# A change to a kernel

A Trainium2 kernel in raw Bass. Each change is traced through the code before it is run; then its result is given, and at the end why.

## The inputs

The reference program's inputs, by name, type and shape:

~~~text
x: float32 [4096, 256]
adj: float32 [4096, 4096]
L0_gnn_W: float32 [256, 256]
L0_gnn_b: float32 [256]
L1_gnn_W_sa: float32 [256, 256]
L1_gnn_a_sa: float32 [1, 512]
L1_gnn_W_gcnb: float32 [256, 256]
L1_gnn_b_gcnb: float32 [256]
L1_gnn_Wa: float32 [1, 512]
L1_gnn_ba: float32 [1]
L1_gnn_Wb: float32 [1, 512]
L1_gnn_bb: float32 [1]
~~~

## The kernel

This version passes the check below. Parts that the changes do not touch are left out, as marked.

~~~python
from contextlib import ExitStack
import numpy as np
import concourse.bass as bass
from concourse import mybir
ALU = mybir.AluOpType
ACT = mybir.ActivationFunctionType
AX = mybir.AxisListType.X
F32, F16, F8 = mybir.dt.float32, mybir.dt.float16, mybir.dt.float8e4
U8, U32 = mybir.dt.uint8, mybir.dt.uint32
RMAX = bass.bass_isa.ReduceOp.max
RADD = bass.bass_isa.ReduceOp.add
P = 128
N = 4096
D = 256
T = N // P
# ... lines 16 to 34 left out
NP = T // 2
# ... lines 36 to 49 left out
PROD = ("M3", "M4", "M1", "M6", "M2", "M5", "M7")
NPROD = len(PROD)
# ... lines 52 to 76 left out
def build(nc, x, adj, W0, b0, Wsa, asa, Wg, bg, Wa, ba, Wb, bb, out):
# ... lines 78 to 90 left out
    fa4 = at("fa4", [P, NP, 4, ROW], F16, O_X)
    zf = at("zf", [P, T, ROW], F32, O_Z)
    zz = at("zz", [P, NP, 4 * ROW], F16, O_Z)
    dd = at("dd", [P, NP, 8 * ROW], U8, O_Z)
# ... lines 95 to 129 left out
    slrow = area("slrow", [T, P], F32)
# ... lines 131 to 140 left out
    ident = area("ident", [P, P], F32)
# ... lines 142 to 145 left out
    sc = area("sc", [P, 40], F32)
    area = Area(O_PERS, O_PERS + KD * 2 * WC * 2 + KD * D * 4)
    lc = area("lc", [P, 4, P + 2], F32)
    s52 = area("s52", [P, 2, P + 2], F32)
    t134 = area("t134", [P, P], F32)
    col = iter(range(40))
    column = lambda n=1: (lambda a: slice(a[0], a[-1] + 1))([next(col) for _ in range(n)])
    XM, BAB = column(len(XCUT) - 1), column(2)
    XMX, XALL, XG, SX, K64 = (column() for _ in range(5))
    TMP, WMX, WN, AL, IAL, WS = (column() for _ in range(6))
    HINVA, EXS, QSC, QB = (column() for _ in range(4))
    NM, NMAX, WZ, MH = (column() for _ in range(4))
    MH2 = column(2)
    BN, MV, VE, RS, DEG, REC = (
        slice(0, 6), slice(6, 8), slice(8, 9), slice(9, 10), slice(10, 11), slice(11, 12))
    small = iter(range(48))
    pair = lambda n=2: (lambda a: slice(a[0], a[-1] + 1))([next(small) for _ in range(n)])
    ATT, TH, EXT, BN2, MV2 = (pair(4), pair(4)), pair(4), pair(4), pair(12), pair(4)
    D2, RE2, CE, VE2, RS2, SH2 = (pair() for _ in range(6))
    two = lambda part, n: sc1[:, part].rearrange("p (a b) -> p a b", b=n)
    a8d = nc.dram_tensor("a8_scratch", [NPAN, P, T, PW], U8)
    x1d = nc.dram_tensor("x1_scratch", [N, D], F32)
    sld = nc.dram_tensor("sl_scratch", [N], F32)
    sl0d = nc.dram_tensor("sl0_scratch", [2 * PW], F32)
    hd = nc.dram_tensor("h_scratch", [P, T, 2 * ROW], F16)
    with ExitStack() as ctx:
        ps = ctx.enter_context(nc.psum_tensor("ps", [P, 8, 512], F32))
        block_sem = lambda name: ctx.enter_context(nc.semaphore(name))
        S = {}
        for name in (
            "wts_in", "w0_in", "wsq_ready", "wsum_ready", "wnorm_ready", "alpha_pow",
            "const_ready", "xmax_part", "xmax_all", "wabs_ready", "wz_all", "sx_ready", "cast_act", "cast_dve",
            "xt_done", "xt_ready", "z_done", "zf_act", "zf_dve", "yhi_ready", "ylo_ready", "acc_done", "zb_ready",
            "r_ready", "stat_ready", "rstd_ready",
# ... lines 180 to 186 stand in the diff
            "gates_ready", "tanh_ready", "gated_ready", "attend_done",
            "sigmoid_ready", "ystat_ready", "yrstd_ready", "yshift_ready", "out_ready", "dve_step", "pool_step",
            "passed_pe", "passed_dve", "passed_act", "passed_sp", "passed_pool", "x1r_used",
        ):
            S[name] = block_sem(name)
        several = lambda name, n: [block_sem(f"{name}{c}") for c in range(n)]
        x_in, strip_in = several("x_in", len(XCUT) - 1), several("strip_in", RING)
        codes_out, x1_out = several("codes_out", SLOTS), several("x1_out", X1RING)
        panel_in, slb_in, h_out = (several(name, 2) for name in ("panel_in", "slb_in", "h_out"))
        fb_in, x1r_in, out_sent = several("fb_in", NCH), block_sem("x1r_in"), block_sem("out_sent")
        XTP = lambda t: ps[:, 4 + t % 2, 0:D]
        ZP = lambda t: ps[:, 6 + t % 2, 0:D]
        ACC = lambda n: ps[:, n % PT, 0:YC]
        U = lambda n: ps[:, n % PT, 0:D]
        BG = lambda n: ps[:, 4 + n % 2, 0:WG]
        BH, BT = ps[:, 6, 0:D], ps[:, 7, 0:D]
        FIRST_52 = (4, 7)
        PH = lambda b: ps[:, 4 + b, :]
        halves = lambda a: a[:].rearrange("p e c -> p (e c)")[:, 2:2 * P + 2].rearrange("p (a b) -> p a b", b=P)
        x_view = x.rearrange("(t p) d -> p t d", p=P)
        adj_view = adj.rearrange("(j p) c -> p j c", p=P)
        on_act = lambda s: s % 2 == 0
        def casts_until(s):
            mine = sum(on_act(i) for i in range(s + 1))
            return mine, s + 1 - mine
        def z_is_copied(eng, t):
            eng.wait_ge(*((S["zf_act"], t + 1) if t < ZACT else (S["zf_dve"], t + 1 - ZACT)))
        def g_sums(eng, p):
            eng.wait_ge(S["g_ready"], 2 * p + 2)
            eng.tensor_tensor(gb[:, 2, :], gb[:, 0, :], gb[:, 1, :], ALU.add)
            eng.tensor_tensor(fs[:, 0, :], gb[:, 0, H1], gb[:, 1, H2], ALU.subtract)
# ... lines 218 to 227 left out
        DIFF_ORDER = (0, 2, 1, 3, 4)
        def gate(eng, sem, value, passed):
            eng.wait_ge(sem, value)
            eng.sem_inc(S[passed], 1)
        block = ctx.enter_context(nc.Block())
        @block.sync
        def _(sp):
# ... lines 235 to 273 left out
            for m in range(2):
                sp.dma_start(pan[:, m], a8d[m]).then_inc(panel_in[m], 16)
# ... lines 276 to 291 left out
            sp.wait_ge(S["slrow_ready"], 1)
            sp.dma_start(sld.rearrange("(t p) -> t p", p=P), slrow[:]).then_inc(S["sl_out"], 16)
# ... lines 294 to 297 left out
            sp.wait_ge(S["sl_out"], 16)
            for c in range(SLOTS):
                sp.wait_ge(codes_out[c], 32 * len(range(c, NQ, SLOTS)))
            def sp_panel(s, m):
                gate(sp, S["masked"], s * NCH + NCH, "passed_sp")
                gate(sp, S["prod_done"], s * NPROD + NPROD, "passed_sp")
                sp.dma_start(pan[:, m], a8d[s + 2]).then_inc(panel_in[m], 16)
# ... lines 305 to 323 left out
        @block.gpsimd
        def _(pool):
            pool.memset(ident[:], 0.0).then_inc(S["pool_step"], 1)
            pool.wait_ge(S["pool_step"], 1)
            pool.affine_select(out=ident[:], in_=ident[:], compare_op=ALU.not_equal, fill=1.0, base=0,
                               pattern=[[-1, P]], channel_multiplier=1).then_inc(S["const_ready"], 1)
            pool.wait_ge(S["const_ready"], 2)
            pool.wait_ge(S["wabs_ready"], 1)
            pool.partition_all_reduce(wabs[:, 1, :], wabs[:, 0, :], P, RADD).then_inc(S["wz_all"], 1)
            pool.wait_ge(S["xmax_part"], 1)
            pool.partition_all_reduce(sc[:, XALL], sc[:, XMX], P, RMAX).then_inc(S["xmax_all"], 1)
            pool.wait_ge(S["wsq_ready"], 1)
            pool.partition_all_reduce(wsum[:], wsq[:, 1, :], P, RADD).then_inc(S["wsum_ready"], 1)
            pool.wait_ge(S["wnorm_ready"], 1)
            pool.tensor_tensor(sc[:, WN], sc[:, WMX], sc[:, MH], ALU.pow).then_inc(S["alpha_pow"], 1)
            pool.wait_ge(S["wts_in"], 16 * (WTS - 1))
            def z_with_bias(n):
                if n >= 2:
                    pool.wait_ge(S["r_ready"], n - 1)
                z_is_copied(pool, n)
                pool.tensor_tensor(zb[:, n % 2, :], zf[:, n, 0:D], b0b[:], ALU.add).then_inc(S["zb_ready"], 1)
            for n in range(2):
                z_with_bias(n)
            for n in range(T):
                ln = lnst[:, n % 2, :]
                pool.wait_ge(S["stat_ready"], n + 1)
                pool.tensor_tensor(ln[:, RS], ln[:, VE], sc[:, MH], ALU.pow).then_inc(S["rstd_ready"], 1)
                if n + 2 < T:
                    z_with_bias(n + 2)
                if n == 3:
# ... lines 354 to 361 stand in the diff
                                   ).then_inc(S["bias_ready"], 1)
            def pool_rstd(s):
                gate(pool, S["ystat_ready"], s + 1, "passed_pool")
                pool.tensor_tensor(sc1[:, RS2], sc1[:, VE2], sc[:, MH2], ALU.pow).then_inc(S["yrstd_ready"], 1)
                gate(pool, S["yrstd_ready"], s + 1, "passed_pool")
                for e in range(2):
                    c = SH2.start + e
                    p_ = pool.tensor_scalar(sc1[:, c:c + 1], sc1[:, RS2.start + e:RS2.start + e + 1],
                                            two(MV2, 2)[:, e, 0:1], -1.0, ALU.mult, ALU.mult)
                p_.then_inc(S["yshift_ready"], 1)
            pool_bias(0)
            with pool.Fori(0, NPAN // 2 - 1) as k:
                for i in range(2):
                    pool_bias(k * 2 + (i + 1))
                    pool_rstd(k * 2 + i)
            pool_bias(NPAN - 1)
            pool_rstd(NPAN - 2)
            for e in range(2):
                one = lambda part: sc1[:, part.start + e:part.start + e + 1]
                pool.wait_ge(S["ystat_ready"], NPAN + e)
                pool.tensor_tensor(one(RS2), one(VE2), sc[:, MH], ALU.pow).then_inc(S["yrstd_ready"], 1)
                pool.wait_ge(S["yrstd_ready"], NPAN + e)
                pool.tensor_scalar(one(SH2), one(RS2), two(MV2, 2)[:, e, 0:1], -1.0, ALU.mult, ALU.mult
                                   ).then_inc(S["yshift_ready"], 1)
        def cast_waits(eng, s):
            qq = s // GS
            eng.wait_ge(strip_in[s % RING], 16 * (s // RING + 1))
            if qq >= SLOTS:
                eng.wait_ge(S["acc_done"], PT * (qq - SLOTS + 1))
                eng.wait_ge(codes_out[qq % SLOTS], 32 * (qq // SLOTS))
# ... lines 392 to 400 left out
        def _(act):
# ... lines 402 to 438 left out
            def proj_copies(n):
# ... lines 440 to 453 left out
                act.activation(gb[:, n % 2, :], BG(n)[:, 0:GC], ACT.Copy, scale=GSC).then_inc(S["g_ready"], 1)
# ... lines 455 to 494 left out
            def exp_chunk(s, slot, c, nth=0, first=False, behind={}):
                if not first:
                    gate(act, S["elow_ready"], s * NCH + c + 1 - ER, "passed_act")
                    if c == 0:
                        gate(act, slb_in[slot], nth * 16, "passed_act")
                for jj in range(CH):
                    jb = c * CH + jj
                    if jj in behind:
                        behind[jj](0)
                    e_ = act.activation(ec[:, c % ER, jj, :], slb[:, slot, :], ACT.Exp, scale=-(1 - SLOPE),
                                        bias=nsb[:, jb:jb + 1])
                e_.then_inc(S["exp_done"], 1)
            def high_chunk(s, c, first=False):
                if not first:
                    gate(act, S["echunk_done"], s * NCH + c + 1 - NCH, "passed_act")
                gate(act, S["masked"], s * NCH + c + 1, "passed_act")
                act.activation(em[:, c, 0], ec[:, c % ER], ACT.Copy, scale=MU / EDGE_VAL
                               ).then_inc(S["ehigh_ready"], 1)
            def gates(s, m):
                gate(act, S["ext_ready"], s + 1, "passed_act")
# ... lines 515 to 519 left out
                gate(act, S["tanh_ready"], s * 4 + 4, "passed_act")
                act.activation(sc1[:, ATT[m]], sc1[:, TH], ACT.Copy, scale=0.5, bias=0.5).then_inc(S["gates_ready"], 1)
            def gated(s, m, first=False):
                gate(act, S["gates_ready"], s + 1, "passed_act")
                gate(act, S["bias_ready"], s + 1, "passed_act")
                if not first:
                    gate(act, S["attend_done"], s, "passed_act")
                for e in range(2):
                    a_ = act.activation(wb[:, e, :], w[:, e, :], ACT.Copy, scale=two(ATT[m], 2)[:, 1, e:e + 1])
                a_.then_inc(S["gated_ready"], 1)
            def sigmoid(s):
                gate(act, S["attend_done"], s + 1, "passed_act")
                act.activation(sg[:], sg[:], ACT.Tanh, scale=sc[:, HINVA]).then_inc(S["sigmoid_ready"], 1)
            def norm(s, first=False):
                gate(act, S["yshift_ready"], s + 1, "passed_act")
                if not first:
                    gate(act, out_sent, s * 16, "passed_act")
                for e in range(2):
                    c, b = RS2.start + e, SH2.start + e
                    a_ = act.activation(ot[:, e, :], sg[:, e, :], ACT.Identity, scale=sc1[:, c:c + 1],
                                        bias=sc1[:, b:b + 1])
                a_.then_inc(S["out_ready"], 1)
            def low_m34(u):
                gate(act, S["prod_done"], u * NPROD + 2, "passed_act")
                act.copy(lc[:, 0:2, :], ps[:, 0:2, P + 2:2 * P + 4]).then_inc(S["low_m34"], 1)
            def low_m1(u):
                gate(act, S["prod_done"], u * NPROD + 3, "passed_act")
                act.copy(lc[:, 2, 0:P], ps[:, 2, P:2 * P]).then_inc(S["low_m1"], 1)
            def low_m52(u, first=False):
                gate(act, S["prod_done"], u * NPROD + 6, "passed_act")
                gate(act, S["mid_read"], u * 2 + 1, "passed_act")
                if first:
                    for i, bank in enumerate(FIRST_52):
                        a_ = act.copy(lc[:, i, :], ps[:, bank, P + 2:2 * P + 4])
# ... lines 554 to 561 stand in the diff
                n = 1 - m
                exp_chunk(s + 1, n, 0, nth)
                high_chunk(s, 2)
                if not ramp:
                    norm(s - 2, second)
                    low_m52(s)
                high_chunk(s, 3)
                if not ramp:
                    low_m67(s)
                gates(s, m)
                exp_chunk(s + 1, n, 1)
                if ramp:
                    low_m34(s + 1)
                high_chunk(s + 1, 0)
                exp_chunk(s + 1, n, 2)
                if not ramp:
                    low_m34(s + 1)
                exp_chunk(s + 1, n, 3)
                high_chunk(s + 1, 1)
                sigmoid(s - 1)
                gated(s, m)
# ... lines 583 to 602 stand in the diff
                act.wait_ge(x1_out[j], 16 * T // X1RING)
            act.wait_ge(S["proj_done"], T)
            exp_chunk(0, 0, 3, first=True)
            gates(0, 0)
            gated(0, 0, first=True)
            high_chunk(0, 2, True)
            high_chunk(0, 3, True)
            low_m52(1)
            exp_chunk(1, 1, 0, 1)
            exp_chunk(1, 1, 1)
            high_chunk(1, 0)
            low_m67(1)
            exp_chunk(1, 1, 2)
            high_chunk(1, 1)
            exp_chunk(1, 1, 3)
            act_step(1, 1, 2, ramp=True)
            act_step(2, 0, 2, second=True)
            with act.Fori(1, NPAN // 2 - 1) as k:
                act_step(k * 2 + 1, 1, k + 2)
                act_step(k * 2 + 2, 0, k + 2)
            high_chunk(NPAN - 1, 2)
            norm(NPAN - 3)
            low_m52(NPAN - 1)
            high_chunk(NPAN - 1, 3)
            low_m67(NPAN - 1)
            gates(NPAN - 1, 1)
            sigmoid(NPAN - 2)
            gated(NPAN - 1, 1)
            norm(NPAN - 2)
            for e in range(2):
                act.wait_ge(S["attend_done"], NPAN + e)
# ... lines 634 to 641 left out
        def _(dve):
# ... lines 643 to 667 left out
            def z_scale():
                dve.wait_ge(S["wz_all"], 1)
                st.then(dve.tensor_reduce(sc[:, WZ], wabs[:, 1, :], AX, ALU.max))
# ... lines 671 to 695 left out
            def weight_norm():
                dve.wait_ge(S["wsum_ready"], 1)
                st.then(dve.tensor_reduce(sc[:, TMP], wsum[:], AX, ALU.max))
# ... lines 699 to 724 left out
            dve.tensor_reduce(sc[:, XMX], sc[:, XM], AX, ALU.max).then_inc(S["xmax_part"], 1)
# ... lines 726 to 740 left out
            def forms_lo(p):
                dve.wait_ge(S["ghi_ready"], p + 1)
                dve.tensor_tensor(fa4[:, p, 0:2, P + 2:2 * P + 4], gb[:, 0:3:2, 0:P + 2], fa4[:, p, 0:2, 0:P + 2],
                                  ALU.subtract)
                dve.tensor_tensor(fa4[:, p, 2:4, P + 2:2 * P + 4], gb[:, 1:3, P:GC], fa4[:, p, 2:4, 0:P + 2],
                                  ALU.subtract)
                z = zz[:, p, 0:3 * D].rearrange("p (a b) -> p a b", b=D)
                dve.tensor_tensor(z[:, :, P:D], fs[:], z[:, :, 0:P], ALU.subtract).then_inc(S["forms_ready"], 1)
            def h_lo(n):
                t, h = n, h_place(n)
                dve.wait_ge(S["hhi_ready"], n + 1)
                dve.scalar_tensor_tensor(out=h[:, 1, D:HC], in0=q[:, t:t + 1], scalar=KAPPA, in1=h[:, 0, D:HC],
                                         op0=ALU.mult, op1=ALU.subtract)
                dve.scalar_tensor_tensor(out=h[:, 1, 0:D], in0=BH, scalar=qa[:, t:t + 1],
                                         in1=h[:, 0, 0:D], op0=ALU.mult, op1=ALU.subtract
                                         ).then_inc(S["hlo_ready"], 1)
            def difference(slot, op, p0=0, p1=NP):
                o, a, b = differences(slot, op, p0, p1)
                return dve.scalar_tensor_tensor(out=o, in0=b, scalar=0x7f7f7f7f, in1=a, op0=ALU.bitwise_and,
                                                op1=ALU.bitwise_xor)
# ... lines 761 to 765 left out
            def degree(n):
# ... lines 767 to 770 left out
                st.then(dve.tensor_scalar(ln[:, DEG], ps[:, n % PT, D:YC], 1.0 / EDGE_VAL, 1.0, ALU.mult, ALU.max))
# ... lines 772 to 815 left out
            h_lo(0)
# ... lines 817 to 820 left out
            h_lo(1)
            x1t_lo(2)
            normalize(3)
            forms_lo(0)
            cast(1)
            h_lo(2)
# ... lines 827 to 829 left out
            h_lo(3)
            normalize(4)
            cast(1)
            for n in range(PT + 2, T + 3):
                more = n // PT + 1 < NQ and n < T
                if n - 1 < T:
                    degree(n - 1)
                if n == T + 2:
                    dve.wait_ge(S["ex_ready"], T)
                    dve.tensor_scalar(nsr[:], ex[:, :, 3], -1.0, None, ALU.mult).then_inc(S["nsr_ready"], 1)
                    dve.wait_ge(S["nsr_ready"], 1)
                    dve.tensor_reduce(sc[:, NM], nsr[:], AX, ALU.max).then_inc(S["nsr_max"], 1)
                    dve.tensor_copy(slc[:], ex[:, :, 2]).then_inc(S["sl_ready"], 1)
                if PT + 2 < n < T + 2:
                    h_lo(n - 3)
                if n - 1 < T:
                    residual(n - 1)
                if n - 2 < T:
                    x1t_lo(n - 2)
                if n - 1 < T:
                    stats(n - 1)
                if n % 2 == 0 and n < T + 2:
                    forms_lo((n - 3) // 2)
                if more:
                    cast(1)
                if n - 1 < T:
                    normalize(n - 1)
                if more:
                    cast(1)
                if T - 2 <= n <= T:
                    if n == T - 2:
                        dve.wait_ge(panel_in[0], 16)
                    for op in (DIFF_ORDER[0:2], DIFF_ORDER[2:4], DIFF_ORDER[4:])[n - T + 2]:
                        difference(0, op, 0, NP - 2).then_inc(S["diff_ready"], 1)
# ... lines 864 to 884 stand in the diff
                st.sync()
                st.then(dve.tensor_scalar(ta[:], ta[:], 0.0, 1 - SLOPE, ALU.max, ALU.mult))
                st.sync()
                dve.tensor_tensor(tb[:], tb[:], ta[:], ALU.add).then_inc(S["arg_ready"], 1)
            def denominators():
                dve.wait_ge(S["rr_ready"], 1)
                dve.tensor_scalar(epsr[:], rr[:], EPS * MU * KAPPA, 1e-30, ALU.mult, ALU.max
                                  ).then_inc(S["epsr_ready"], 1)
            def mask_chunk(s, slot, c):
                gate(dve, S["exp_done"], s * NCH + c + 1, "passed_dve")
                dve.scalar_tensor_tensor(out=ec[:, c % ER], in0=ec[:, c % ER], scalar=1.0,
                                         in1=pan[:, slot, c * CH:(c + 1) * CH, :].bitcast(F8), op0=ALU.min,
                                         op1=ALU.mult).then_inc(S["masked"], 1)
            def low_chunk(s, c):
                gate(dve, S["ehigh_ready"], s * NCH + c + 1, "passed_dve")
                dve.scalar_tensor_tensor(out=em[:, c, 1], in0=ec[:, c % ER], scalar=MU / EDGE_VAL, in1=em[:, c, 0],
                                         op0=ALU.mult, op1=ALU.subtract).then_inc(S["elow_ready"], 1)
            def some_differences(u, slot, ops, done=NPROD):
                gate(dve, S["prod_done"], (u - 1) * NPROD + done, "passed_dve")
                for op in ops:
                    difference(slot, op).then_inc(S["diff_ready"], 1)
            def middle(u):
                gate(dve, S["low_m34"], u + 1, "passed_dve")
                dve.tensor_tensor(m34[:], ps[:, 0:2, 0:P + 2], lc[:, 0:2, :], ALU.add).then_inc(S["mid_read"], 1)
                gate(dve, S["mid_read"], u * 2 + 1, "passed_dve")
                st.then(dve.tensor_tensor(t134[:], halves(m34)[:, 0, :], halves(m34)[:, 1, :], ALU.add))
            def middle_m1(u):
                gate(dve, S["low_m1"], u + 1, "passed_dve")
                st.sync()
# ... lines 914 to 921 stand in the diff
                        s_ = dve.tensor_tensor(s52[:, i, :], ps[:, bank, 0:P + 2], lc[:, i, :], ALU.add)
# ... lines 923 to 928 stand in the diff
                for e, c in ((0, 0), (1, P)):
# ... lines 930 to 943 stand in the diff
                gate(dve, S["echunk_done"], s * NCH + NCH, "passed_dve")
                if first:
                    dve.wait_ge(S["epsr_ready"], 1)
                st.then(dve.tensor_tensor(sc1[:, D2], h[:, :, D], epsr[:, tiles], ALU.add))
                st.sync()
                st.then(dve.reciprocal(sc1[:, RE2], sc1[:, D2]))
                gate(dve, S["gated_ready"], s + 1, "passed_dve")
                st.sync()
                st.then(dve.scalar_tensor_tensor(out=sc1[:, CE], in0=sc1[:, RE2], scalar=KAPPA * EDGE_VAL / 2,
                                                 in1=two(ATT[m], 2)[:, 0, :], op0=ALU.mult, op1=ALU.mult))
                if not first:
                    gate(dve, S["out_ready"], s, "passed_dve")
                st.sync()
                for e in range(2):
                    d_ = dve.scalar_tensor_tensor(out=sg[:, e, :], in0=h[:, e, 0:D],
                                                  scalar=sc1[:, CE.start + e:CE.start + e + 1], in1=wb[:, e, :],
                                                  op0=ALU.mult, op1=ALU.add)
                d_.then_inc(S["attend_done"], 1)
            def statistics(s):
                gate(dve, S["sigmoid_ready"], s + 1, "passed_dve")
                gate(dve, x1r_in, s * 16 + 16, "passed_dve")
                dve.scalar_tensor_tensor(out=sg[:], in0=sg[:], scalar=0.5, in1=x1r[:], op0=ALU.mult, op1=ALU.add
                                         ).then_inc(S["x1r_used"], 1)
                gate(dve, S["x1r_used"], s + 1, "passed_dve")
                for e in range(2):
                    st.then(dve.bn_stats(two(BN2, 6)[:, e, :], sg[:, e, :]))
                gate(dve, S["dve_step"], st.n + st.base, "passed_dve")
                for e in range(2):
                    st.then(dve.bn_aggr(two(MV2, 2)[:, e, :], two(BN2, 6)[:, e, :]))
                st.sync()
                dve.tensor_scalar(sc1[:, VE2], two(MV2, 2)[:, :, 1], EPS, None, ALU.add
                                  ).then_inc(S["ystat_ready"], 1)
            def attend_tile(s, m, e):
                one = lambda part: sc1[:, part.start + e:part.start + e + 1]
                h = ps[:, 4 + 2 * m + e, :]
# ... lines 979 to 992 left out
                dve.wait_ge(x1r_in, s * 16 + 16)
                st.then(dve.scalar_tensor_tensor(out=sg[:, e, :], in0=sg[:, e, :], scalar=0.5, in1=x1r[:, e, :],
                                                 op0=ALU.mult, op1=ALU.add))
                st.sync()
                st.then(dve.bn_stats(two(BN2, 6)[:, e, :], sg[:, e, :]))
                st.sync()
                st.then(dve.bn_aggr(two(MV2, 2)[:, e, :], two(BN2, 6)[:, e, :]))
                st.sync()
                dve.tensor_scalar(one(VE2), two(MV2, 2)[:, e, 1:2], EPS, None, ALU.add).then_inc(S["ystat_ready"], 1)
            def dve_step(s, m, nth, ramp=False):
                n = 1 - m
                gate(dve, panel_in[n], nth * 16, "passed_dve")
                mask_chunk(s + 1, n, 0)
                low_chunk(s, 3)
                if not ramp:
                    sums_67(s)
                    some_differences(s + 1, n, DIFF_ORDER)
                mask_chunk(s + 1, n, 1)
                low_chunk(s + 1, 0)
                if ramp:
                    middle(s + 1)
                attend(s - 1, n, ramp)
                mask_chunk(s + 1, n, 2)
                if not ramp:
                    middle(s + 1)
                low_chunk(s + 1, 1)
                middle_m1(s + 1)
                statistics(s - 1)
                mask_chunk(s + 1, n, 3)
                low_chunk(s + 1, 2)
# ... lines 1023 to 1039 stand in the diff
            mask_chunk(0, 0, 3)
            low_chunk(0, 2)
            middle_m1(1)
            denominators()
            low_chunk(0, 3)
            mask_chunk(1, 1, 0)
            sums_52(1)
            low_chunk(1, 0)
            mask_chunk(1, 1, 1)
            sums_67(1)
            mask_chunk(1, 1, 2)
            low_chunk(1, 1)
            dve.wait_ge(panel_in[0], 32)
            some_differences(2, 0, DIFF_ORDER)
            mask_chunk(1, 1, 3)
            low_chunk(1, 2)
            dve_step(1, 1, 2, ramp=True)
            dve_step(2, 0, 2)
            n0, per_pair = st.n, 2 * 11
            with dve.Fori(1, NPAN // 2 - 1) as k:
                st.n, st.base = n0, k * per_pair - per_pair
                dve_step(k * 2 + 1, 1, k + 2)
                dve_step(k * 2 + 2, 0, k + 2)
                assert st.n - n0 == per_pair, st.n - n0
            st.n, st.base = n0 + (NPAN // 2 - 2) * per_pair, 0
            low_chunk(NPAN - 1, 3)
            sums_67(NPAN - 1)
            attend(NPAN - 2, 0)
            statistics(NPAN - 2)
            for e in range(2):
                attend_tile(NPAN - 1, 1, e)
        @block.tensor
        def _(pe):
            pe.wait_ge(S["const_ready"], 2)
            for _ in range(WARM):
                pe.transpose(ps[:, 4, 0:P], ident[:], ident[:])
            def xt_step(t):
# ... lines 1077 to 1080 left out
                for k in range(KD):
                    mm = pe.transpose(XTP(t)[:, k * P:(k + 1) * P], xs[:, t, k * P:(k + 1) * P], ident[:])
# ... lines 1083 to 1112 left out
            def t_step(n):
# ... lines 1114 to 1118 left out
                for k in range(KD):
                    mm = pe.transpose(BT[:, k * P:(k + 1) * P], x1[:, n % X1RING, k * P:(k + 1) * P], ident[:])
                mm.then_inc(S["x1t_done"], 1)
            def p_step(n):
# ... lines 1123 to 1127 left out
                if n >= 2:
                    pe.wait_ge(S["g_ready"], n - 1)
# ... lines 1130 to 1166 left out
            def product(slot, name, p0=0, p1=NP, bank=None):
                if bank is None:
                    bank = {"M3": 0, "M5": 0, "M4": 1, "M2": 1, "M1": 2, "M7": 2, "M6": 3}[name]
                side = {"M2": 0, "M4": 1, "M5": 2, "M3": 3, "M1": 0, "M6": 1, "M7": 2}[name]
                diff = {"M1": 0, "M2": 1, "M6": 2, "M5": 3, "M7": 4}
                for p in range(p0, p1):
                    if name == "M3":
                        a = pan[:, slot, 2 * p, 0:P]
                    elif name == "M4":
                        a = pan[:, slot, 2 * p + 1, P:2 * P]
                    else:
                        d0 = 12 * P + diff[name] * P
                        a = dd[:, p, d0:d0 + P]
                    if name in ("M2", "M3", "M4", "M5"):
                        g, c = fa4[:, p, side, 0:2 * P + 4], P + 2
                    else:
                        g, c = zz[:, p, side * D:(side + 1) * D], P
                    mm = pe.matmul(ps[:, bank, 0:2 * c], a.bitcast(F8), g, start=(p == 0), stop=(p == NP - 1))
                if p1 == NP:
                    mm.then_inc(S["prod_done"], 1)
            early = NP - 2
            pe.wait_ge(panel_in[0], 16)
            pe.wait_ge(S["forms_ready"], early)
            pe.wait_ge(S["stat_ready"], T - 3)
            product(0, "M3", 0, early)
            t_step(T - 2)
            pe.wait_ge(S["stat_ready"], T - 2)
            product(0, "M4", 0, early)
            p_step(T - 2)
            pe.wait_ge(S["stat_ready"], T - 1)
            pe.wait_ge(S["diff_ready"], 1)
            product(0, "M1", 0, early)
            pe.wait_ge(S["forms_ready"], NP - 1)
            product(0, "M3", early, NP - 1)
            product(0, "M4", early, NP - 1)
            t_step(T - 1)
            pe.wait_ge(S["stat_ready"], T)
            pe.wait_ge(S["diff_ready"], 2)
            product(0, "M6", 0, early)
            p_step(T - 1)
# ... lines 1207 to 1214 stand in the diff
            product(0, "M3", NP - 1, NP)
            product(0, "M4", NP - 1, NP)
            pe.wait_ge(S["diff_ready"], NDIFF + 1)
            product(0, "M1", early, NP)
            pe.wait_ge(S["diff_ready"], NDIFF + 2)
            product(0, "M6", early, NP)
# ... lines 1221 to 1228 stand in the diff
                    for e_part, h_part in ((0, 0), (0, 1), (1, 0)):
                        mm = pe.matmul(PH(2 * m + e)[:, 0:HC], em[:, c, e_part, i, e * P:(e + 1) * P],
                                       fb[:, jb, h_part, 0:HC], start=(jb == 0 and e_part + h_part == 0),
                                       stop=(jb == T - 1 and e_part == 1))
                return mm
            def e_chunk(s, m, c):
                gate(pe, S["elow_ready"], s * NCH + c + 1, "passed_pe")
                e_half(m, c, 0)
                e_half(m, c, 1).then_inc(S["echunk_done"], 1)
            def free_products(s, m, nth):
                gate(pe, S["m52_read"], s + 1, "passed_pe")
                gate(pe, panel_in[1 - m], nth * 16, "passed_pe")
                product(1 - m, "M3")
                product(1 - m, "M4")
            def outer_products(s, m):
                gate(pe, S["m67_read"], s + 1, "passed_pe")
                gate(pe, S["diff_ready"], s * NDIFF + (2 * NDIFF + 1), "passed_pe")
                product(1 - m, "M1")
                gate(pe, S["diff_ready"], s * NDIFF + (2 * NDIFF + 2), "passed_pe")
                product(1 - m, "M6")
            def onto_products(s, m):
                gate(pe, S["mid_read"], s * 2 + 3, "passed_pe")
                gate(pe, S["diff_ready"], s * NDIFF + 3 * NDIFF, "passed_pe")
                product(1 - m, "M2")
                product(1 - m, "M5")
            def last_product(s, m):
                gate(pe, S["mid_read"], s * 2 + 4, "passed_pe")
                product(1 - m, "M7")
            def pe_step(s, m, nth):
                gate(pe, S["attend_done"], s - 1, "passed_pe")
                e_chunk(s, m, 0)
                free_products(s, m, nth)
                e_chunk(s, m, 1)
                outer_products(s, m)
                e_chunk(s, m, 2)
# ... lines 1264 to 1279 stand in the diff
            outer_products(1, 1)
            e_chunk(1, 1, 2)
            onto_products(1, 1)
            e_chunk(1, 1, 3)
            last_product(1, 1)
            with pe.Fori(1, NPAN // 2 - 1) as k:
                pe_step(k * 2, 0, k + 1)
                pe_step(k * 2 + 1, 1, k + 2)
            pe_step(NPAN - 2, 0, NPAN // 2)
            pe.wait_ge(S["attend_done"], NPAN - 2)
            for e in range(2):
                for c in range(NCH):
                    if e == 0:
                        pe.wait_ge(S["elow_ready"], (NPAN - 1) * NCH + c + 1)
                    mm = e_half(1, c, e)
                mm.then_inc(S["tile_done"], 1)
_INS = ['x', 'adj', 'L0_gnn_W', 'L0_gnn_b', 'L1_gnn_W_sa', 'L1_gnn_a_sa', 'L1_gnn_W_gcnb', 'L1_gnn_b_gcnb',
        'L1_gnn_Wa', 'L1_gnn_ba', 'L1_gnn_Wb', 'L1_gnn_bb']
def kernel(**inputs):
    import numpy as _np
    import concourse.bacc as _bacc
    from concourse import mybir as _mybir
    from concourse.bass_utils import run_bass_kernel_spmd as _run
    nc = _bacc.Bacc("TRN2", target_bir_lowering=False, num_devices=1)
    arrays, args = {}, []
    for name in _INS:
        a = _np.ascontiguousarray(inputs[name])
        arrays[f"in_{name}_dram"] = a
        args.append(nc.dram_tensor(f"in_{name}_dram", a.shape, _mybir.dt.from_np(a.dtype), kind="ExternalInput").ap())
    o = nc.dram_tensor("out_0_dram", (N, D), _mybir.dt.float32, kind="ExternalOutput").ap()
    build(nc, *args, o)
    r = _run(nc, [arrays], core_ids=[0])
    return r.results[0]["out_0_dram"]
~~~

## The check

Each version is built for the chip and then run in the instruction-level simulator with its race detector on. The run must end, and the outputs must be finite and agree with the reference within bounds. A version can fail by a data race, a semaphore race, a deadlock, NaN or inf, wrong values, a read of memory that it has not written, or a refusal by the build. The simulator fills memory that was never written with NaN and refuses most reads of bytes that still belong to an earlier tile.

## Change 1, to the kernel above

~~~diff
--- before.py
+++ after.py
@@ -180,7 +180,7 @@
             "x1_ready", "x1t_done", "x1t_ready", "x1t_lo_ready", "wps_ready", "proj_done",
             "g_ready", "gsum_ready", "ghi_ready", "forms_ready",
             "q_ready", "qa_ready", "hhi_ready", "hlo_ready", "nsr_ready",
-            "nsr_max", "nmax_ready", "arg_ready", "rr_ready", "sl_ready", "slt_done", "slrow_ready", "sl_out",
+            "nsr_max", "nmt_done", "nmax_ready", "arg_ready", "rr_ready", "sl_ready", "slt_done", "slrow_ready", "sl_out",
             "sl0_out", "ex_ready", "alpha_ready", "slb_ready", "masked", "exp_done", "ehigh_ready", "elow_ready",
             "diff_ready", "prod_done", "low_m34", "low_m1", "low_m52", "low_m67", "mid_read", "m52_read", "m67_read",
             "comb_ready", "ext_ready", "bias_ready", "echunk_done", "tile_done", "epsr_ready",
@@ -354,8 +354,6 @@
                     g_sums(pool, 0)
                 if n >= 4 and n % 2 == 0:
                     g_sums(pool, (n - 2) // 2)
-            pool.wait_ge(S["nsr_max"], 1)
-            pool.partition_all_reduce(sc[:, NMAX], sc[:, NM], P, RMAX).then_inc(S["nmax_ready"], 1)
             def pool_bias(s):
                 gate(pool, S["comb_ready"], s + 1, "passed_pool")
                 pool.tensor_tensor(w[:], w[:], bgb[:].unsqueeze(1).broadcast_to([P, 2, D]), ALU.add
@@ -554,8 +552,8 @@
                 else:
                     a_ = act.copy(lc[:, 0:2, :], ps[:, 0:2, P + 2:2 * P + 4])
                 a_.then_inc(S["low_m52"], 1)
-            def low_m67(u):
-                gate(act, S["prod_done"], u * NPROD + NPROD, "passed_act")
+            def low_m67(u, first=False):
+                gate(act, S["prod_done"], u * NPROD + NPROD + first, "passed_act")
                 gate(act, S["mid_read"], u * 2 + 2, "passed_act")
                 act.copy(lc[:, 2:4, 0:P], ps[:, 2:4, P:2 * P]).then_inc(S["low_m67"], 1)
             def act_step(s, m, nth, ramp=False, second=False):
@@ -583,20 +581,18 @@
                 low_m1(s + 1)
             for sem, n in zip(("cast_act", "cast_dve"), casts_until(NSTRIP - 1)):
                 act.wait_ge(S[sem], n)
-            low_m34(0)
-            low_m1(0)
             act.wait_ge(S["slb_ready"], 2)
-            exp_chunk(0, 0, 0, first=True)
-            exp_chunk(0, 0, 1, first=True, behind={6: lambda u: low_m52(u, first=True)})
+            exp_chunk(0, 0, 0, first=True, behind={4: low_m34, 5: low_m1, 7: lambda u: low_m52(u, first=True)})
+            exp_chunk(0, 0, 1, first=True, behind={6: lambda u: low_m67(u, first=True)})
             act.wait_ge(S["acc_done"], T)
             for j in range(SLOTS):
                 act.wait_ge(codes_out[j], 32 * len(range(j, NQ, SLOTS)))
             high_chunk(0, 0, True)
-            low_m67(0)
+            act.wait_ge(S["m52_read"], 1)
+            low_m34(1)
             act.wait_ge(S["arg_ready"], 1)
             act.activation(rr[:], tb[:], ACT.Exp).then_inc(S["rr_ready"], 1)
             high_chunk(0, 1, True)
-            low_m34(1)
             exp_chunk(0, 0, 2, first=True)
             low_m1(1)
             for j in range(X1RING):
@@ -864,21 +860,24 @@
             assert next(todo, None) is None
             g_sums(dve, NP - 1)
             dve.tensor_scalar(nsb[:], ex[:, :, 3], -(1 - SLOPE), None, ALU.mult).then_inc(S["slb_ready"], 1)
-            forms_lo(NP - 1)
-            for op in DIFF_ORDER:
-                difference(0, op, NP - 2, NP).then_inc(S["diff_ready"], 1)
+            dve.wait_ge(S["nmt_done"], 1)
+            dve.tensor_reduce(sc[:, NMAX], ps[:, 5, P:2 * P], AX, ALU.max).then_inc(S["nmax_ready"], 1)
             for m in range(2):
                 dve.wait_ge(slb_in[m], 16)
             dve.wait_ge(S["nmax_ready"], 1)
             dve.tensor_scalar(slb[:], slb[:], sc[:, NMAX], None, ALU.min).then_inc(S["slb_ready"], 1)
+            forms_lo(NP - 1)
+            for op in DIFF_ORDER:
+                difference(0, op, NP - 2, NP).then_inc(S["diff_ready"], 1)
+            def row_ends():
+                h_lo(T - 1)
+                dve.wait_ge(S["slt_done"], 1)
+                dve.tensor_scalar(slrow[:], ps[0:T, 5, 0:P], sc[0:T, NMAX], None, ALU.min
+                                  ).then_inc(S["slrow_ready"], 1)
             def row_factors():
-                h_lo(T - 1)
                 for c in range(2):
                     st.then(dve.tensor_scalar(rab[:, :, c], ex[:, :, c], sc[:, BAB.start + c:BAB.start + c + 1], 0.5,
                                               ALU.add, ALU.mult))
-                dve.wait_ge(S["slt_done"], 1)
-                dve.tensor_scalar(slrow[:], ps[0:T, 5, 0:P], sc[0:T, NMAX], None, ALU.min
-                                  ).then_inc(S["slrow_ready"], 1)
                 dve.wait_ge(S["sl_ready"], 1)
                 st.then(dve.tensor_scalar(ta[:], slc[:], sc[:, NMAX], None, ALU.subtract))
                 st.then(dve.tensor_scalar(tb[:], slc[:], SLOPE, sc[:, QB], ALU.mult, ALU.add))
@@ -914,8 +913,7 @@
                 st.then(dve.tensor_tensor(t134[:], lc[:, 2, 0:P], t134[:], ALU.add))
                 st.sync()
                 dve.tensor_tensor(t134[:], ps[:, 2, 0:P], t134[:], ALU.add).then_inc(S["mid_read"], 1)
-            def sums_52(u, first=False):
-                wq = w[:].rearrange("p e (h c) -> p (e h) c", c=P)
+            def read_52(u, first=False):
                 gate(dve, S["low_m52"], u + 1, "passed_dve")
                 if first:
                     for i, bank in enumerate(FIRST_52):
@@ -923,6 +921,8 @@
                 else:
                     s_ = dve.tensor_tensor(s52[:], ps[:, 0:2, 0:P + 2], lc[:, 0:2, :], ALU.add)
                 s_.then_inc(S["m52_read"], 1)
+            def add_52(u, first=False):
+                wq = w[:].rearrange("p e (h c) -> p (e h) c", c=P)
                 if not first:
                     gate(dve, S["gated_ready"], u, "passed_dve")
                 gate(dve, S["m52_read"], u + 1, "passed_dve")
@@ -930,14 +930,21 @@
                     e_ = dve.tensor_tensor(two(EXT, 2)[:, e, :], s52[:, e, c:c + 2], m34[:, e, c:c + 2], ALU.add)
                 e_.then_inc(S["ext_ready"], 1)
                 st.then(dve.tensor_tensor(wq[:, 1:3, :], halves(s52), halves(m34), ALU.add))
-            def sums_67(u):
-                wq = w[:].rearrange("p e (h c) -> p (e h) c", c=P)
+            def sums_52(u):
+                read_52(u)
+                add_52(u)
+            def read_67(u):
                 gate(dve, S["low_m67"], u + 1, "passed_dve")
                 dve.tensor_tensor(s67[:], ps[:, 2:4, 0:P], lc[:, 2:4, 0:P], ALU.add).then_inc(S["m67_read"], 1)
+            def add_67(u):
+                wq = w[:].rearrange("p e (h c) -> p (e h) c", c=P)
                 gate(dve, S["m67_read"], u + 1, "passed_dve")
                 st.then(dve.tensor_tensor(s67[:], s67[:], t134[:].unsqueeze(1).broadcast_to([P, 2, P]), ALU.add))
                 st.sync()
                 dve.tensor_tensor(wq[:, 0:4:3, :], s67[:], wq[:, 1:3, :], ALU.subtract).then_inc(S["comb_ready"], 1)
+            def sums_67(u):
+                read_67(u)
+                add_67(u)
             def attend(s, m, first=False):
                 tiles = bass.ds(s * 2, 2)
                 h = ps[:, 4 + 2 * m:6 + 2 * m, :]
@@ -1023,17 +1030,19 @@
                 sums_52(s + 1)
             middle(0)
             middle_m1(0)
-            row_factors()
-            dve.wait_ge(panel_in[1], 16)
             some_differences(1, 1, DIFF_ORDER[0:2], done=4)
             mask_chunk(0, 0, 0)
+            read_67(0)
+            row_ends()
+            read_52(0, first=True)
             for i in range(2):
                 dve.wait_ge(h_out[i], 16 * (T - 2) // 2)
-            sums_52(0, first=True)
+            low_chunk(0, 0)
+            add_52(0, first=True)
+            add_67(0)
+            some_differences(1, 1, DIFF_ORDER[2:], done=NPROD + 1)
             mask_chunk(0, 0, 1)
-            sums_67(0)
-            low_chunk(0, 0)
-            some_differences(1, 1, DIFF_ORDER[2:])
+            row_factors()
             middle(1)
             low_chunk(0, 1)
             mask_chunk(0, 0, 2)
@@ -1207,8 +1216,10 @@
             pe.wait_ge(S["g_ready"], T - 1)
             pe.wait_ge(S["diff_ready"], NDIFF)
             product(0, "M2", 0, early, bank=FIRST_52[1])
+            pe.wait_ge(S["g_ready"], T)
+            pe.wait_ge(S["nsr_max"], 1)
+            pe.transpose(ps[:, 5, P:2 * P], sc[:, NM].broadcast_to([P, P]), ident[:]).then_inc(S["nmt_done"], 1)
             product(0, "M5", 0, early, bank=FIRST_52[0])
-            pe.wait_ge(S["g_ready"], T)
             pe.wait_ge(S["sl_ready"], 1)
             pe.transpose(ps[0:T, 5, 0:P], slc[:], ident[:]).then_inc(S["slt_done"], 1)
             pe.wait_ge(S["forms_ready"], NP)
@@ -1221,8 +1232,12 @@
             pe.wait_ge(S["diff_ready"], 2 * NDIFF)
             product(0, "M2", early, NP, bank=FIRST_52[1])
             product(0, "M5", early, NP, bank=FIRST_52[0])
+            pe.wait_ge(S["mid_read"], 1)
+            pe.wait_ge(panel_in[1], 16)
+            product(1, "M3")
             pe.wait_ge(S["mid_read"], 2)
             product(0, "M7")
+            product(1, "M4")
             def e_half(m, c, e):
                 for i in range(CH):
                     jb = c * CH + i
@@ -1264,16 +1279,15 @@
                 onto_products(s, m)
                 e_chunk(s, m, 3)
                 last_product(s, m)
-            free_products(0, 0, 1)
             pe.wait_ge(S["hlo_ready"], T)
-            pe.wait_ge(S["g_ready"], T)
             outer_products(0, 0)
+            pe.wait_ge(S["m52_read"], 1)
+            pe.wait_ge(S["slrow_ready"], 1)
             for c in range(NCH):
                 pe.wait_ge(fb_in[c], 16)
                 e_chunk(0, 0, c)
                 if c < 2:
                     (onto_products, last_product)[c](0, 0)
-            pe.wait_ge(S["slrow_ready"], 1)
             e_chunk(1, 1, 0)
             free_products(1, 1, 2)
             e_chunk(1, 1, 1)
~~~

### Trace

1. Hunks in the diff's order.
- Semaphore `nmt_done` is added.
- Pool loses its `nsr_max` wait and the `partition_all_reduce` into `sc[:, NMAX]`.
- `low_m67` gains `first`, which raises its `prod_done` threshold by 1.
- The ACT prologue moves `low_m34(0)`, `low_m1(0)`, `low_m52(0)` and `low_m67(0)` between exps, adds an `m52_read` wait and moves `low_m34(1)` earlier.
- The DVE tail reduces `ps[:, 5, P:2 * P]` into NMAX, moves `forms_lo(NP - 1)` and the last differences later, and splits `row_ends` from `row_factors`.
- `sums_52` and `sums_67` split into read and add parts.
- The DVE prologue is reordered and `dve.wait_ge(panel_in[1], 16)` goes.
- PE adds a transpose into bank 5, columns P:2P.
- PE issues `product(1, "M3")` and `product(1, "M4")` around `product(0, "M7")`.
- PE drops `free_products(0, 0, 1)`, and moves the `slrow_ready` wait ahead of `e_chunk(0, 0, 0)`.

2. Is the new maximum right? `nsr_max` is incremented by the DVE reduction into `sc[:, NM]`, and PE waits for it. The operand `sc[:, NM].broadcast_to([P, P])` holds NM[p] along row p. Its transpose gives every output partition all 128 values, and the DVE maximum along X gives the global maximum on each partition. The output is 128 fp32 columns inside bank 5, and the VectorE may read PSUM. The later `slb` operation waits for `nmax_ready`, so the value itself is sound.

3. Is bank 5 free for that transpose? `BG(n)` is bank `4 + n % 2`, so `BG(31)` is bank 5. PE waits for `g_ready` at T = 32, incremented by the ACT copy of `BG(31)[:, 0:GC]`. That wait is now ahead of the transpose, and the old reader is covered.

4. What about the second transpose into the same bank? PE order is: transpose to columns 128:256 with `nmt_done`, `product(0, "M5", ...)` in bank 4, `pe.wait_ge(S["sl_ready"], 1)`, then `pe.transpose(ps[0:T, 5, 0:P], ...)`. DVE increments `sl_ready` at n == T + 2, before `g_sums(dve, NP - 1)`, before `nsb`, and before the NMAX reduction. So the PE write to bank 5, partitions 0-31, has no wait on `nmax_ready`, while DVE may still be reading bank 5 on the same partitions. Fourteen M5 matmuls lie between, but that is time and not an edge. The columns are disjoint (0:128 against 128:256), yet the Trainium skill's PSUM page says that a collision goes by bank and 32-partition quadrant, disjoint columns included. This is an unordered bank conflict. Whether the detector compares at bank granularity is not visible here.

5. Product counts. For panel 0 the increments run M3=1, M4=2, M1=3, M6=4, M2=5, M5=6. Then `product(1, "M3")` gives 7, `product(0, "M7")` gives 8, and `product(1, "M4")` gives 9.
- `low_m67(0, first=True)` waits for 7 + 7... corrected: u = 0, so `0 * 7 + 7 + 1` = 8, which is M7 done.
- `low_m34(1)` waits for 9, both of panel 1's products.
- `some_differences(1, 1, DIFF_ORDER[2:], done=NPROD + 1)` waits for 8, after the last read of panel 0's `dd`.
The counts agree.

6. Banks of the early products. `product(1, "M3")` writes bank 0 after `mid_read` 1, which is `middle(0)` reading banks 0 and 1, itself after `low_m34(0)`. `M4` in bank 1 is behind the same edge. `product(0, "M7")` needs bank 2 free, and `mid_read` 2 follows both `low_m1(0)` and `middle_m1(0)`. These are ordered.

7. Does the cycle of waits close? ACT's exp chunk 0 needs `prod_done` 2, 3, 6 and `mid_read` 1. DVE's `middle(0)` needs only `low_m34` 1. `low_m67(0)` in exp chunk 1 needs `prod_done` 8, hence `mid_read` 2, hence `low_m1` 1, which ACT issued earlier. DVE's `mask_chunk(0, 0, 0)` needs `exp_done` 1. `read_67(0)` needs `low_m67` 1. `row_ends` needs `slt_done`. `read_52` then releases `m52_read` 1, on which ACT waits after `high_chunk(0, 0)`; that needs `masked` 1, already given. DVE's `low_chunk(0, 0)` needs `ehigh_ready` 1. `mask_chunk(0, 0, 1)` needs `exp_done` 2. `row_factors` then gives `arg_ready` to ACT. No cycle appears.

8. `lc` reuse: `low_m34(1)` overwrites `lc[:, 0:2]`, last read by `read_52(0)`. The added `m52_read` wait covers it. For `lc[:, 2]`, `low_m1(1)` comes after ACT waited `arg_ready`, which follows `read_67(0)` on DVE.

9. The removed DVE wait. Who orders panel 1's bytes for DVE? SP issues `sp.dma_start(pan[:, m], a8d[m]).then_inc(panel_in[m], 16)` for m = 0 and 1. DVE formerly executed `dve.wait_ge(panel_in[1], 16)` directly before `some_differences(1, 1, DIFF_ORDER[0:2], done=4)`. Now the only gate there is `prod_done` ≥ 0 * 7 + 4. That fourth increment is `product(0, "M6", early, NP)`, a read of panel 0's differences.

10. Could PE's new wait supply the edge? `pe.wait_ge(panel_in[1], 16)` stands after M2 and M5, that is after `prod_done` 6. DVE's gate passes at 4, before it. `middle(0)` and `middle_m1(0)` rest on `low_m34` and `low_m1`, whose thresholds are 2 and 3. `panel_in[0]` is another semaphore. `slb_in[m]` counts other DMAs, whose lines are left out. SP lines 276 to 291 and some earlier DVE lines are left out, but no printed edge carries panel 1 to DVE. So, by the printed lines alone, nothing orders `difference(1, op)`'s read of `pan[:, 1]` after the DMA that writes it.

11. Other new accesses. `e_chunk(0, 0, 0)` writes banks 4 and 5 after `m52_read` 1 and `slrow_ready` 1, covering their readers. `read_52` and `read_67` now write `s52` and `s67` before the `h_out` waits; the placement of `s67` is left out, so nothing is concluded.

12. Weighing: the DVE read of `pan[:, 1]` without its DMA wait is missing on every schedule as an ordering edge, and the bank 5 overlap of step 4 is a second unordered pair, met earlier in program order. Both belong to the same class. No deadlock or wrong count was found. The forecast is a data race reported by the detector.

Verdict before the run: it fails with a data race (chance of passing: 9 in 100).

### Result

The version failed with a data race.

~~~text
PsumBankConflict: PSUM bank conflict (core 0): DVE READ(ps) and the earlier PE WRITE(ps) both use PSUM bank 5, partitions 0-31, and nothing orders them: the earlier instruction is PE instruction #2732 and engine DVE is only synchronized with PE instructions through #2717.
Prior Instruction I-7831 :  PE Matmult wait:S[sl_ready]>=1 out=[dt.float32@ps_set+2560:[[4096, 32], [1, 128]]] in=[dt.float32@ident_95_set:[[128, 128], [1, 128]], dt.float32@slc_79_set:[[32, 128], [1, 32]]] start_tensor_calc=True stop_tensor_calc=True is_transpose=True tile_size=(128, 32) tile_position=(0, 0)  update:S[slt_done]++1
Current Instruction I-3925 : DVE TensorReduce wait:S[nmt_done]>=1 out=[dt.float32@sc_100_set+24:[[40, 128], [1, 1]]] in=[dt.float32@ps_set+2688:[[4096, 128], [1, 128]]] op=AluOpType.max axis=AxisListType.X  update:S[nmax_ready]++1
~~~

## Trying a fix

Step 4 found it: DVE TensorReduce I-3925 reads bank 5 while PE transpose I-7831, #2732, writes partitions 0-31; DVE knows PE only through #2717. PE must wait for `nmax_ready`. Steps 9 and 10 name a second edge that no printed line gives: if the left-out lines do not give it either, DVE needs `panel_in[1]` back before panel 1's differences.

~~~diff
--- before.py
+++ after.py
@@ -1031,4 +1031,5 @@
             middle(0)
             middle_m1(0)
+            dve.wait_ge(panel_in[1], 16)
             some_differences(1, 1, DIFF_ORDER[0:2], done=4)
             mask_chunk(0, 0, 0)
@@ -1222,4 +1223,5 @@
             product(0, "M5", 0, early, bank=FIRST_52[0])
             pe.wait_ge(S["sl_ready"], 1)
+            pe.wait_ge(S["nmax_ready"], 1)
             pe.transpose(ps[0:T, 5, 0:P], slc[:], ident[:]).then_inc(S["slt_done"], 1)
             pe.wait_ge(S["forms_ready"], NP)
~~~

The transpose of `slc` now follows the DVE maximum, which needs only `nmt_done` from an earlier PE instruction, so no cycle closes. The `panel_in[1]` wait orders the panel 1 read after its DMA, and the same semaphore already releases PE. No count changes. The remaining risk is hidden overlap: `read_67` writes `s67` before the `h_out` waits, and its placement is left out. The printed bank, product and difference counts agree, so passing is more likely than not. Chance of passing: 80 in 100.

The patched version passed the check.

The run confirms that the two waits together pass; the patched version was not run on a chip. The `nmax_ready` wait cures the fault. "Needs only `nmt_done`" is loose: `g_sums(dve, NP - 1)` ahead on DVE also needs `g_ready` 32. "DVE needs `panel_in[1]` back" guesses at left-out lines: it may add more order than needed, and it takes back the change's removal of that wait.

## Why change 1 failed

The deciding rule is on the skill's PSUM page: two engines on one bank and 32-partition quadrant conflict, even at disjoint columns. Before the change NMAX came from a Pool all-reduce, so this PSUM read did not exist. On a chip an overlap in time would give a `PSUM_COLLISION` error and wrong data for the reader, here NMAX; whether the two would overlap was not run.

The trace in hindsight. Step 4 decided it, and the result settles its doubt about bank granularity.

Step 12 overstates the second fault: the DVE read of `pan[:, 1]` is called "missing on every schedule as an ordering edge". Steps 9 and 10 found only that no printed line orders it, with SP and DVE lines left out. The failing run reported another pair, and the patched version has the `panel_in[1]` wait again, so neither run shows a race there. Whether a left-out line orders the pair is not shown. The counts in step 5 (6, 7, 8, 9) hold.

To carry over. When a new engine read is placed in a PSUM bank that another engine writes again later, check that the next write into the same bank and quadrant is ordered after that read's completion, directly or through other waits, disjoint columns included; a semaphore incremented before the read does not order it.
